# Stacked cross-attention, MLP, quantised self-attention and gated feed-forward layers

A Trainium2 kernel in raw Bass, and a series of changes to it. Each change is traced through the code, then its result is given.

The kernel keeps the input resident in `X` as 16 tiles of 128 rows, loaded in four chunks of four tiles, and takes it through three chained cross-attention layers, an MLP, a quantised self-attention layer, a quantised cross-attention layer and a gated feed-forward layer. Each engine has its own program in one block. The tensor engine transposes and multiplies into PSUM, the scalar engine evacuates PSUM and runs the activations, the vector engine does maxima, normalisations and residuals, and gpsimd does powers and probability scaling. Tile loops peel the first and last four tiles and run the middle ones in `Fori(1, NCH - 1)`, with work on later tiles started ahead. Named semaphores order the engines and the DMAs against one another; each group of input loads has a semaphore in `s_in`, which its readers wait on before the first use. The sync queue issues the weight and `X` loads, and later the round trip through `scratch` and the stores.

## The inputs

The reference program's inputs, by name, type and shape:

~~~text
x: float32 [2, 1024, 256]
ctx_1024: float32 [2, 77, 256]
mask_BxS2_bf1: bool [2, 77]
mask_BxS_ik0: int32 [2, 1024]
L0_xattn_Wq: float32 [256, 256]
L0_xattn_Wk: float32 [256, 256]
L0_xattn_Wv: float32 [256, 256]
L0_xattn_Wo: float32 [256, 256]
L0_xattn_g_q: float32 [256]
L0_xattn_g_c: float32 [256]
L0_xattn_g_out: float32 [256]
L1_xattn_Wq: float32 [256, 256]
L1_xattn_bq: float32 [256]
L1_xattn_Wk: float32 [256, 256]
L1_xattn_bk: float32 [256]
L1_xattn_Wv: float32 [256, 256]
L1_xattn_bv: float32 [256]
L2_xattn_Wq: float32 [256, 256]
L2_xattn_bq: float32 [256]
L2_xattn_Wk: float32 [256, 256]
L2_xattn_bk: float32 [256]
L2_xattn_Wv: float32 [256, 256]
L2_xattn_bv: float32 [256]
L2_xattn_Wo: float32 [256, 256]
L2_xattn_bo: float32 [256]
L2_xattn_W1: float32 [256, 1024]
L2_xattn_b1: float32 [1024]
L2_xattn_W2: float32 [1024, 256]
L2_xattn_b2: float32 [256]
L3_xattn_ln1_g: float32 [256]
L3_xattn_ln1_b: float32 [256]
L3_xattn_ln2_g: float32 [256]
L3_xattn_ln2_b: float32 [256]
L3_xattn_ln3_g: float32 [256]
L3_xattn_ln3_b: float32 [256]
L3_xattn_a1_wq: float32 [256, 256]
L3_xattn_a1_wk: float32 [256, 256]
L3_xattn_a1_wv: float32 [256, 256]
L3_xattn_a1_wo: float32 [256, 256]
L3_xattn_a1_bo: float32 [256]
L3_xattn_a2_wq: float32 [256, 256]
L3_xattn_a2_wk: float32 [256, 256]
L3_xattn_a2_wv: float32 [256, 256]
L3_xattn_a2_wo: float32 [256, 256]
L3_xattn_a2_bo: float32 [256]
L3_xattn_ff_w1: float32 [256, 2048]
L3_xattn_ff_b1: float32 [2048]
L3_xattn_ff_w2: float32 [1024, 256]
L3_xattn_ff_b2: float32 [256]
L3_xattn_d_q1: float32 [1]
L3_xattn_d_k1: float32 [1]
L3_xattn_d_v1: float32 [1]
L3_xattn_d_w1: float32 [1]
L3_xattn_d_q2: float32 [1]
L3_xattn_d_k2: float32 [1]
L3_xattn_d_v2: float32 [1]
L3_xattn_d_w2: float32 [1]
~~~

## The kernel

This version passes the check below. Parts that the changes do not touch are left out, as marked.

~~~python
from contextlib import ExitStack
import concourse.bass as bass
from concourse import mybir
ALU = mybir.AluOpType
ACT = mybir.ActivationFunctionType
F32 = mybir.dt.float32
F16 = mybir.dt.float16
BF16 = mybir.dt.bfloat16
I32 = mybir.dt.int32
U8 = mybir.dt.uint8
AX = mybir.AxisListType.X
P = 128
B, S, D, H, M = 2, 1024, 256, 16, 77
HD = D // H
DC = D // P
HH = H // DC
T = B * S // P
TB = S // P
CT = 4
R = CT * P
NCH = T // CT
CB = NCH // B
G = 4
NG = H // G
GS = 6
PIECES = [(0, 0, 0, GS), (1, 0, GS, HH - GS), (1, (HH - GS) * M, HH, 2 * GS - HH), (2, 0, 2 * GS, H - 2 * GS)]
SAB = 4
TS = 32
F2 = 4 * D
F3 = 8 * D
SCALE = HD ** -0.5
ROUND = 12582912.0
HROUND = 1024.0
NEG = -1e30
COLS = ["L0_xattn_g_q", "L0_xattn_g_c", "L1_xattn_bq", "L1_xattn_bk", "L2_xattn_bq", "L2_xattn_bk",
        "L3_xattn_ln1_g", "L3_xattn_ln1_b", "L3_xattn_ln2_g", "L3_xattn_ln2_b", "L3_xattn_ln3_g", "L3_xattn_ln3_b"]
COL_B1 = len(COLS)
COL_FB1 = COL_B1 + F2 // D
NCOL = COL_FB1 + F3 // D
ROWS = ["L0_xattn_g_out", "L1_xattn_bv", "L2_xattn_bv", "L2_xattn_bo", "L2_xattn_b2",
        "L3_xattn_a1_bo", "L3_xattn_a2_bo", "L3_xattn_ff_b2"]
DELTAS = ["L3_xattn_d_q1", "L3_xattn_d_k1", "L3_xattn_d_v1", "L3_xattn_d_w1",
          "L3_xattn_d_q2", "L3_xattn_d_k2", "L3_xattn_d_v2", "L3_xattn_d_w2"]
WEIGHTS = ["L0_xattn_Wk", "L0_xattn_Wv", "L1_xattn_Wk", "L1_xattn_Wv", "L2_xattn_Wk", "L2_xattn_Wv",
# ... lines 45 to 47 left out
def program(nc, a, out, scratch):
    with ExitStack() as ctx:
        def sb(name, shape, dt=F32):
            return ctx.enter_context(nc.sbuf_tensor(name, shape, dt))
        def ps(name, shape, dt=F32):
            return ctx.enter_context(nc.psum_tensor(name, shape, dt))
        def sem(name):
            return ctx.enter_context(nc.semaphore(name))
        X = sb("X", [P, T, D])
# ... lines 57 to 59 left out
        W = {n: spare[:, i * DC * D:(i + 1) * DC * D].rearrange("p (k n) -> p k n", k=DC) for i, n in enumerate(WEIGHTS[0:8])}
        for n in WEIGHTS[8:]:
            W[n] = sb("w_" + n, [P, a[n].shape[0] // P, a[n].shape[1]])
        WT = {n: sb("wt_" + n, [P, DC, D]) for n in ("L1_xattn_Wq",)}
# ... lines 64 to 66 left out
        FW1 = big[:].rearrange("p (k n) -> p k n", k=DC)
        rows = {n: sb("row_" + n, [P, D]) for n in ROWS}
        delta = sb("delta", [P, 8])
        inv = sb("inv", [P, 8])
        sim_scale = sb("sim_scale", [P, 2])
        out_scale = sb("out_scale", [P, 2])
        tmp2 = sb("tmp2", [P, 2])
        vecs = sb("vecs", [NCOL, D])
        cols = sb("cols", [P, DC, NCOL])
        ident = sb("ident", [P, P])
        ident16 = sb("ident16", [P, P], F16)
# ... lines 78 to 80 left out
        keep = sb("keep", [P, T])
        keep_i = sb("keep_i", [T, P], I32)
        keep_r = sb("keep_r", [T, P])
        kmask_u = sb("kmask_u", [P, B, M], U8)
        kmask = sb("kmask", [P, B, M])
        kbias = sb("kbias", [1, B, GS, M], BF16)
        ones16 = sb("ones16", [1, P], BF16)
# ... lines 88 to 94 left out
        KT = [sb(f"KT{i}", [P, DC, B * M]) for i in range(4)]
        VS = [sb(f"VS{i}", [M, B, D]) for i in range(3)]
        V3 = sb("V3", [M, B, D], BF16)
        VC = sb("VC", [M, H, TS])
        VC16 = sb("VC16", [M, H, TS], BF16)
        KBN = B * DC * HH * M
        kq = sb("kq", [P, 2 * KBN])
        KB = [kq[:, i * KBN:(i + 1) * KBN].rearrange("p (b k h m) -> p b k h m", b=B, k=DC, h=HH) for i in range(2)]
# ... lines 103 to 112 left out
        XT = sb("XT", [P, DC, R])
        AT1 = sb("AT1", [P, DC, R])
        QT = sb("QT", [P, DC, R])
        GL = QT
        vt = QT[0:M, 0, :]
        def stage(u):
            return (QT[:], AT1[:], QTr[:].rearrange("p (k j) c q -> p k (j c q)", k=2))[u // 2][:, u % 2, :]
        E = sb("E", [P, 2, H * M])
        ET_space = sb("ET", [P, NG, G * P])
        ET = ET_space[0:M]
# ... lines 123 to 128 left out
        OT = sb("OT", [P, DC, P])
# ... lines 130 to 138 left out
        QM = et_all[:, 0:S].bitcast(BF16).rearrange("p (h q) -> p h q", h=H)
        PT = et_all[:, S:2 * S].bitcast(BF16).rearrange("p (i n) -> p i n", i=2)
        EX = spare.rearrange("p (i n) -> p i n", i=SAB)
        E4 = [E[:, 0, :], E[:, 1, :], spare[:, 0:H * M], spare[:, H * M:2 * H * M]]
        e_all = E[:].rearrange("p i n -> p (i n)")
        RN = e_all[:, 0:SAB * S // 2].bitcast(F16).rearrange("p (i n) -> p i n", i=SAB)
# ... lines 145 to 149 left out
        SP = ps("SP", [P, NG, 512])
        TP = ps("TP", [P, 2, 512])
        MP = ps("MP", [P, 2, 512])
        TP16 = [TP[:, i, :].bitcast(F16) for i in range(2)]
        KV_BANKS = [MP, TP]
        WT_BANKS = [TP[:, 0, :], MP[:, 0, :], MP[:, 1, :]]
        block = ctx.enter_context(nc.Block())
        names = {}
        def sm_(name):
            if name not in names:
                names[name] = sem(name)
            return names[name]
        xrow = a["x"].rearrange("b s d -> (b s) d").rearrange("(t p) d -> p t d", p=P)
        orow = out.rearrange("b s d -> (b s) d").rearrange("(t p) d -> p t d", p=P)
        srow = scratch.rearrange("b m q -> b (m q)").rearrange("b (t p d) -> b p t d", p=P, d=D)
        def col(name, k):
            c = COLS.index(name) if isinstance(name, str) else name
            return cols[:, k, c:c + 1]
        s_in = {n: sm_("in_" + n) for n in ("ctx", "small", "kmask", "kv0", "kv", "wq1", "w0", "x", "w2", "wbig", "w3", "mask")}
        class Cross:
            def __init__(self, i, wq, wo, qcol, kb):
                self.i, self.wq, self.wo, self.kb = i, wq, wo, kb
                self.quant = i == 3
            SHARED = ("xn", "xtp", "xt", "qp", "q", "sp", "mx", "sub", "sum", "pr", "rn", "exp", "vc", "trp", "et", "pv", "ot")
            def s(self, name):
                return sm_(f"att_{name}" if name in self.SHARED else f"l{self.i}_{name}")
            def k(self, t):
                return self.i * T + t
        AHEAD = 2
        def row(x, t):
            if isinstance(t, int):
                return x[:, t, :]
            return x[:, bass.ds(t, 1), :].rearrange("p o d -> p (o d)")
        def one(x, t):
            return x[:, t:t + 1] if isinstance(t, int) else x[:, bass.ds(t, 1)]
        def tiles(eng, emit):
            for t in range(CT):
                emit(t, t)
            with eng.Fori(1, NCH - 1) as n:
                for r in range(CT):
                    emit(n * CT + r, r)
            for t in range(T - CT, T):
                emit(t, t % CT)
        def within(t, off):
            return not isinstance(t, int) or 0 <= t + off < T
        def neighbour(chain, c, t, r, off):
            if isinstance(t, int):
                c, u = c + (t + off) // T, (t + off) % T
                return (chain[c], u, u % CT) if 0 <= c < len(chain) else None
            return chain[c], t + off, (r + off) % CT
        L0 = Cross(0, W["L0_xattn_Wq"], W["L0_xattn_Wo"], None, KB[0])
        L1 = Cross(1, WT["L1_xattn_Wq"], None, None, KB[1])
        L2 = Cross(2, W["L2_xattn_Wq"], W["L2_xattn_Wo"], None, KB[0])
        L3 = Cross(3, W["L3_xattn_a2_wq"], W["L3_xattn_a2_wo"], None, KB3)
        CHAIN = [L0, L1, L2]
        @block.sync
        def _(sp):
            sp.dma_start(cx[:], a["ctx_1024"].rearrange("b m d -> m b d")).then_inc(s_in["ctx"], 16)
            def load(n, group):
                sp.dma_start(W[n][:], a[n].rearrange("(k p) n -> p k n", p=P)).then_inc(s_in[group], 16)
            for n in WEIGHTS[0:2]:
                load(n, "kv0")
            for c in range(NCH):
                sp.dma_start(X[:, c * CT:(c + 1) * CT, :], xrow[:, c * CT:(c + 1) * CT, :]).then_inc(s_in["x"], 16)
                if c == 0:
                    for n in ("L0_xattn_Wq", "L0_xattn_Wo"):
                        load(n, "w0")
            load("L1_xattn_Wq", "wq1")
            for n in WEIGHTS[2:8]:
                load(n, "kv")
            for n in ("L2_xattn_Wq", "L2_xattn_Wo"):
                sp.dma_start(W[n][:], a[n].rearrange("(k p) n -> p k n", p=P)).then_inc(s_in["w2"], 16)
            sp.dma_start(W1, a["L2_xattn_W1"].rearrange("(k p) n -> p k n", p=P)).then_inc(s_in["w2"], 16)
            sp.dma_start(W2, a["L2_xattn_W2"].rearrange("(k p) n -> p k n", p=P)).then_inc(s_in["w2"], 16)
            for n in WEIGHTS[13:]:
                sp.dma_start(W[n][:], a[n].rearrange("(k p) n -> p k n", p=P)).then_inc(s_in["w3"], 16)
            for c in range(NCH):
                b, h = c // CB, c % CB
                sp.wait_ge(L1.s("ot"), L1.k(CT * (c + 1)))
                sp.dma_start(scratch[b].rearrange("(k p) q -> p k q", p=P)[:, :, h * R:(h + 1) * R], AT1[:]).then_inc(sm_("at_out"), 16)
                if h == CB - 1:
                    sp.wait_ge(sm_("at_out"), 16 * (c + 1))
                    sp.dma_start(A2[:, b * TB:(b + 1) * TB, :], srow[b]).then_inc(sm_("a2_in"), 16)
            sp.wait_ge(sm_("m_yp"), T)
            sp.dma_start(FW1, a["L3_xattn_ff_w1"].rearrange("(k p) n -> p k n", p=P)).then_inc(s_in["wbig"], 16)
            for c in range(NCH):
                sp.wait_ge(sm_("f_x"), CT * (c + 1))
                sp.dma_start(orow[:, c * CT:(c + 1) * CT, :], X[:, c * CT:(c + 1) * CT, :]).then_inc(sm_("stored"), 16)
            sp.wait_ge(sm_("stored"), 16 * NCH)
        @block.gpsimd
        def _(pool):
# ... lines 241 to 263 left out
            def powers(ready, count, i, src, mean, eps, t0=0, t1=T):
                pool.wait_ge(ready, count)
                g.tensor_scalar(ms[i][:, t0:t1], src[:, t0:t1], mean, eps, ALU.mult, ALU.add)
                g.drain()
                g.tensor_tensor(rstd[i][:, t0:t1], ms[i][:, t0:t1], cst[:, t0:t1], ALU.pow).then_inc(sm_("rstd"), 1)
            def probabilities(L, t, r):
                e = E4[r].rearrange("p (h m) -> p h m", h=H)
                pool.wait_ge(L.s("pr"), L.k(t) + 1)
                if L.quant and within(t, -2):
                    pool.wait_ge(L.s("trp"), (L.k(t) - 1) * NG)
                mm = g.tensor_tensor(e, e, rec[:, r % 2, :].unsqueeze(2).broadcast_to((P, H, M)), ALU.mult)
                if L.quant:
                    g.drain()
# ... lines 277 to 280 left out
            def output_norm(L, t):
                if L is L0 and isinstance(t, int) and t == T - CT:
                    powers(sm_("ssz"), TB, 1, ssz, 1.0 / D, 1e-6, 0, TB)
                if L is L1 and isinstance(t, int) and t == 3:
                    powers(sm_("ssz"), T, 1, ssz, 1.0 / D, 1e-6, TB, T)
            for L in CHAIN:
                def tile(t, r, L=L):
                    output_norm(L, t)
                    probabilities(L, t, r)
                tiles(pool, tile)
            powers(sm_("mv0"), T, 2, mv[0][:, :, 1], 1.0, 1e-5)
            def sa_shift(t, h):
                i = h % 2
                pool.wait_ge(sm_("sa_max"), t * H + h + 1)
                g.tensor_tensor(nms[:, i:i + 1], nmx[:, i:i + 1], sim_scale[:, 0:1], ALU.mult).then_inc(sm_("sa_nms"), 1)
# ... lines 296 to 319 left out
        def _(pe):
            pe.wait_ge(sm_("ident"), 2)
            pe.wait_ge(s_in["small"], 16 * (len(COLS) + 2))
            for k in range(DC):
                pe.transpose(SP[:, 3, k * NCOL:(k + 1) * NCOL], vecs[:, k * P:(k + 1) * P], ident[0:NCOL, 0:NCOL])
            pe.wait_ge(s_in["ctx"], 16)
            for k in range(DC):
                for b in range(B):
# ... lines 328 to 355 left out
            def other_layers():
                pe.wait_ge(s_in["kv"], 16 * 6)
                pe.wait_ge(s_in["wq1"], 16)
                pe.wait_ge(sm_("kt"), 2)
                pe.wait_ge(sm_("vv"), 1)
# ... lines 361 to 376 left out
                pe.wait_ge(sm_("keep"), 1)
            pe.wait_ge(s_in["kv0"], 32)
            keys_and_values(0)
            pe.wait_ge(s_in["w0"], 32)
            def query_transposes(L, t, r):
                pe.wait_ge(L.s("xn"), L.k(t) + 1)
                for k in range(DC):
                    mm = pe.transpose(TP[:, 1, k * P:(k + 1) * P], xn[:, r, k * P:(k + 1) * P], ident[:])
                mm.then_inc(L.s("xtp"), 1)
            def query_projection(L, t, half):
                if L is L2 and half == 0 and isinstance(t, int) and t == 0:
                    pe.wait_ge(s_in["w2"], 64)
                if half == 0:
                    pe.wait_ge(L.s("xt"), L.k(t) + 1)
# ... lines 391 to 397 left out
            def scores(L, t, r, half):
# ... lines 399 to 414 left out
                if half:
                    mm.then_inc(L.s("sp"), 1)
            def heads_of(g):
                return [g // 2 * HH + 2 * q + g % 2 for q in range(G)]
# ... lines 419 to 449 left out
            def cross(chain):
                for t in range(AHEAD + 1):
                    query_transposes(chain[0], t, t)
                    query_projection(chain[0], t, 0)
                    query_projection(chain[0], t, 1)
                for t in range(AHEAD):
                    scores(chain[0], t, t, 0)
                    scores(chain[0], t, t, 1)
                if chain is CHAIN:
                    other_layers()
                def tile(c, t, r):
                    L = chain[c]
                    ahead, fresh, before = (neighbour(chain, c, t, r, off) for off in (AHEAD, AHEAD + 1, -1))
                    if ahead:
                        scores(*ahead, 0)
                    if fresh:
                        query_transposes(*fresh)
                    if ahead:
                        scores(*ahead, 1)
                    e_transposes(L, t, r, 0)
                    if fresh:
                        pe.wait_ge(L.s("xt"), fresh[0].k(fresh[1]) + 1)
                    e_transposes(L, t, r, 1)
                    if fresh:
                        query_projection(*fresh[:2], 0)
                    values(L, t, r, 0)
                    e_transposes(L, t, r, 2)
                    if fresh:
                        query_projection(*fresh[:2], 1)
                    values(L, t, r, 1)
                    e_transposes(L, t, r, 3)
                    if before:
                        project_out(*before[:2])
                    values(L, t, r, 2)
                    values(L, t, r, 3)
                for c in range(len(chain)):
                    tiles(pe, lambda t, r, c=c: tile(c, t, r))
                project_out(chain[-1], T - 1)
# ... lines 488 to 500 left out
            def chunks(emit):
                emit(0)
                with pe.Fori(1, NCH - 1) as n:
                    emit(n)
                emit(NCH - 1)
            cross(CHAIN)
            def mlp_chunk(n):
# ... lines 508 to 510 left out
                for f in range(F2 // P):
# ... lines 512 to 515 left out
                    mm.then_inc(sm_("m_hp"), 1)
                if not (isinstance(n, int) and n == NCH - 1):
                    chunk_transposes(sm_("m_xn"), n + 2, sm_("m_xtp"))
                pe.wait_ge(sm_("m_h"), (n + 1) * (F2 // P))
                mlp_out(n, W2, sm_("m_x"), sm_("m_yp"))
            chunk_transposes(sm_("m_xn"), 1, sm_("m_xtp"))
            chunks(mlp_chunk)
            pe.wait_ge(s_in["w3"], 16 * len(WEIGHTS[13:]))
            pe.wait_ge(sm_("m_x"), T)
            def qkv_chunk(n):
                pe.wait_ge(sm_("a_xt"), DC * (n + 1))
                for u in range(3 * DC):
# ... lines 528 to 540 left out
                    mm.then_inc(sm_("a_p"), 1)
                if not (isinstance(n, int) and n == NCH - 1):
                    chunk_transposes(sm_("a_xn"), n + 2, sm_("a_xtp"))
            chunk_transposes(sm_("a_xn"), 1, sm_("a_xtp"))
            chunks(qkv_chunk)
            pe.wait_ge(sm_("a_rd"), 6 * NCH)
            pe.wait_ge(sm_("a_q"), 6 * NCH)
            def sa_scores(b, t, h):
                k = t * H + h
# ... lines 550 to 580 left out
            def sa_out_projection(t):
                pe.wait_ge(sm_("sa_ot"), t + 1)
                for k in range(DC):
                    mm = pe.matmul(MP[:, 1, 0:D], OT[:, k, :], W["L3_xattn_a1_wo"][:, k, :], start=k == 0, stop=k == DC - 1)
                mm.then_inc(sm_("sa_yp"), 1)
# ... lines 586 to 612 left out
            cross([L3])
            pe.wait_ge(s_in["wbig"], 16)
            def ff_chunk(n):
                pe.wait_ge(sm_("f_xt"), DC * (n + 1))
                if isinstance(n, int) and n == 0:
                    pe.wait_ge(L3.s("z"), T)
                for f in range(F2 // P):
                    for half in (1, 0):
                        if not isinstance(n, int) or n or f >= 2:
                            pe.wait_ge(sm_("f_h" if half == 0 else "f_g"), n * (F2 // P) + f - 1)
                        for k in range(DC):
                            mm = pe.matmul(SP[:, 2 * (f % 2) + half, :], FW1[:, k, half * F2 + f * P:half * F2 + (f + 1) * P], XT[:, k, :],
                                           start=k == 0, stop=k == DC - 1)
                        mm.then_inc(sm_("f_hp"), 1)
                if not (isinstance(n, int) and n == NCH - 1):
                    chunk_transposes(sm_("f_xn"), n + 2, sm_("f_xtp"))
                pe.wait_ge(sm_("f_h"), (n + 1) * (F2 // P))
                mlp_out(n, W["L3_xattn_ff_w2"], sm_("f_x"), sm_("f_yp"))
            chunk_transposes(sm_("f_xn"), 1, sm_("f_xtp"))
            chunks(ff_chunk)
        @block.scalar
        def _(act):
            s = nc.scalar
            for i, n in enumerate(COLS):
                act.dma_start(vecs[i:i + 1, :], a[n].rearrange("(o d) -> o d", o=1)).then_inc(s_in["small"], 16)
            act.dma_start(vecs[COL_B1:COL_FB1, :], a["L2_xattn_b1"].rearrange("(o d) -> o d", d=D)).then_inc(s_in["small"], 16)
            act.dma_start(vecs[COL_FB1:NCOL, :], a["L3_xattn_ff_b1"].rearrange("(o d) -> o d", d=D)).then_inc(s_in["small"], 16)
            act.dma_start(kmask_u[:], a["mask_BxS2_bf1"].rearrange("(o b) m -> o b m", o=1).broadcast_to((P, B, M))).then_inc(s_in["kmask"], 16)
            for i, n in enumerate(DELTAS):
                act.dma_start(delta[:, i:i + 1], a[n].rearrange("(o d) -> o d", o=1).broadcast_to((P, 1))).then_inc(s_in["mask"], 16)
            act.dma_start(keep_i[:], a["mask_BxS_ik0"].rearrange("b s -> (b s)").rearrange("(t p) -> t p", p=P)).then_inc(s_in["mask"], 16)
            for n in ROWS:
                act.dma_start(rows[n][:], a[n].rearrange("(o d) -> o d", o=1).broadcast_to((P, D))).then_inc(s_in["mask"], 16)
            act.wait_ge(s_in["ctx"], 16)
            for b in range(B):
                s.activation(cn[:, b, :], cx[:, b, :], ACT.Square, accum_out=css[:, b:b + 1]).then_inc(sm_("css"), 1)
            act.wait_ge(sm_("cT_p"), 1)
            s.activation(cols[:].rearrange("p k n -> p (k n)"), SP[:, 3, 0:DC * NCOL], ACT.Copy).then_inc(sm_("cols"), 1)
            s.activation(cT[:].rearrange("p k n -> p (k n)"), MP[:, 0, 0:DC * B * M], ACT.Copy).then_inc(sm_("cT"), 1)
            act.wait_ge(sm_("cols"), 1)
            act.wait_ge(sm_("cT_p"), 2)
            for k in range(DC):
                s.activation(cnT[:, k, :], MP[:, 1, k * B * M:(k + 1) * B * M], ACT.Copy, scale=col("L0_xattn_g_c", k)).then_inc(sm_("cT"), 1)
            act.wait_ge(sm_("cst"), 5)
            def evacuate_keys(i):
                act.wait_ge(sm_("kt_p"), i + 1)
                for h in range(DC):
                    src = KV_BANKS[i % 2][:, 0, h * B * M:(h + 1) * B * M]
                    if i == 0:
                        mm = s.activation(KT[i][:, h, :], src, ACT.Copy)
                    elif i == 3:
                        mm = s.activation(KT[i][:, h, :], src, ACT.Identity, scale=inv[:, 5:6], bias=cst[:, T:T + 1])
                    else:
                        mm = s.activation(KT[i][:, h, :], src, ACT.Relu if i == 1 else ACT.Identity, bias=col(f"L{i}_xattn_bk", h))
                    mm.then_inc(sm_("kt"), 1)
            def square_input(t):
                if t >= 2:
                    act.wait_ge(sm_("ss"), t - 1)
                s.activation(junk[:, t % 2, :], X[:, t, :], ACT.Square, accum_out=ss[:, t:t + 1]).then_inc(sm_("ss"), 1)
            def other_layers():
                for i, dst in enumerate((WT["L1_xattn_Wq"], W["L1_xattn_Wk"], W["L1_xattn_Wv"])):
                    act.wait_ge(sm_("wt_p"), i + 1)
                    s.activation(dst[:].rearrange("p k n -> p (k n)"), WT_BANKS[i], ACT.Copy).then_inc(sm_("wt"), 1)
                act.wait_ge(s_in["x"], 16 * NCH)
                for t in range(TB, T):
                    square_input(t)
                evacuate_keys(1)
                evacuate_keys(2)
                act.wait_ge(sm_("inv"), 1)
                evacuate_keys(3)
                act.wait_ge(sm_("keep_p"), 1)
                s.activation(keep[:], MP[:, 0, 0:T], ACT.Copy).then_inc(sm_("keep"), 1)
            evacuate_keys(0)
            def evacuate_xt(ready, ready_n, done, scale=None, bias=None):
                act.wait_ge(ready, ready_n)
                for k in range(DC):
                    if scale is None:
                        mm = s.activation(XT[:, k, :], TP[:, k, :], ACT.Copy)
                    elif bias is None:
# ... lines 692 to 720 left out
            def evacuate_output(L, t, r):
                act.wait_ge(L.s("pv"), L.k(t) + 1)
                src = MP[:, 0, 0:DC * P].rearrange("p (k n) -> p k n", k=DC)
                if L.i != 1:
                    s.activation(OT[:], src, ACT.Copy, scale=out_scale[:, 1:2] if L.quant else 1.0).then_inc(L.s("ot"), 1)
                    return
                if r == 0 and within(t, -CT):
                    act.wait_ge(sm_("at_out"), t * (16 // CT))
                s.activation(AT1[:, :, r * P:(r + 1) * P], src, ACT.Copy).then_inc(L.s("ot"), 1)
            def exponentials(L, t, r):
                act.wait_ge(L.s("sub"), L.k(t) + 1)
                scale = one(keep, t) if L.i == 1 else {0: SCALE, 2: SCALE, 3: sim_scale[:, 1:2]}[L.i]
                s.activation(E4[r], E4[r], ACT.Exp, scale=scale).then_inc(L.s("exp"), 1)
            def square(t, r):
                if within(t, -2):
                    act.wait_ge(sm_("ssz"), t - 1)
                act.wait_ge(L0.s("z"), t + 1)
                s.activation(junk[:, r % 2, :], row(X, t), ACT.Square, accum_out=one(ssz, t)).then_inc(sm_("ssz"), 1)
            def cross(chain):
                for t in range(AHEAD + 1):
                    evacuate_input(chain[0], t)
                    evacuate_queries(chain[0], t, t)
                for t in range(AHEAD - 1):
                    exponentials(chain[0], t, t)
                if chain is CHAIN:
                    other_layers()
                def tile(c, t, r):
                    L = chain[c]
                    ahead, fresh, before, done = (neighbour(chain, c, t, r, off) for off in (AHEAD - 1, AHEAD + 1, -1, -2))
                    if ahead:
                        exponentials(*ahead)
                    if before:
                        evacuate_output(*before)
                    if fresh:
                        evacuate_input(*fresh[:2])
                    for g in range(NG):
                        act.wait_ge(L.s("trp"), L.k(t) * NG + g + 1)
                        if L.quant:
                            s.activation(ET16[:, g, :], TP16[g % 2][0:M, 0:G * P], ACT.Copy, bias=-HROUND).then_inc(L.s("et"), 1)
                        else:
                            s.activation(ET[:, g, :], TP[0:M, g % 2, :], ACT.Copy).then_inc(L.s("et"), 1)
                        if g == 2 and fresh:
                            evacuate_queries(*fresh)
                    if done and done[0] is L0:
                        square(*done[1:])
                for c in range(len(chain)):
                    tiles(act, lambda t, r, c=c: tile(c, t, r))
                evacuate_output(chain[-1], T - 1, CT - 1)
            act.wait_ge(s_in["x"], 16 * NCH)
            for t in range(TB):
                square_input(t)
            cross(CHAIN)
            act.wait_ge(sm_("ssz"), T)
            def act_chunks(emit):
                emit(0)
                with act.Fori(1, NCH - 1) as n:
                    emit(n)
                emit(NCH - 1)
            def mlp_chunk(n):
                for f in range(F2 // P):
                    act.wait_ge(sm_("m_hp"), n * (F2 // P) + f + 1)
                    s.activation(hT[:, f, :], SP[:, f % 4, :], ACT.Gelu_apprx_tanh, bias=col(COL_B1 + f // DC, f % DC)).then_inc(sm_("m_h"), 1)
                if not (isinstance(n, int) and n == NCH - 1):
                    evacuate_xt(sm_("m_xtp"), n + 2, sm_("m_xt"))
            evacuate_xt(sm_("m_xtp"), 1, sm_("m_xt"))
            act_chunks(mlp_chunk)
            def qkv_chunk(n):
                for u in range(3 * DC):
# ... lines 789 to 792 left out
                    s.activation(stage(u), bank, ACT.Identity, scale=inv[:, u // DC:u // DC + 1], bias=cst[:, T:T + 1]).then_inc(sm_("a_rd"), 1)
                if not (isinstance(n, int) and n == NCH - 1):
                    evacuate_xt(sm_("a_xtp"), n + 2, sm_("a_xt"), "L3_xattn_ln1_g", "L3_xattn_ln1_b")
            evacuate_xt(sm_("a_xtp"), 1, sm_("a_xt"), "L3_xattn_ln1_g", "L3_xattn_ln1_b")
# ... lines 797 to 805 left out
            def sa_evacuate_output(t):
                act.wait_ge(sm_("sa_otp"), t + 1)
                s.activation(OT[:].rearrange("p k n -> p (k n)"), MP[:, 1, 0:DC * P], ACT.Copy).then_inc(sm_("sa_ot"), 1)
# ... lines 809 to 817 left out
            def ff_chunk(n):
                for f in range(F2 // P):
                    act.wait_ge(sm_("f_hp"), (n * (F2 // P) + f) * 2 + 1)
                    if not isinstance(n, int) or n or f >= 2:
                        act.wait_ge(sm_("f_h"), n * (F2 // P) + f - 1)
                    s.activation(GL[:, f % 2, :], SP[:, 2 * (f % 2) + 1, :], ACT.Gelu, bias=col(COL_FB1 + 4 + f // DC, f % DC)).then_inc(sm_("f_g"), 1)
                if not (isinstance(n, int) and n == NCH - 1):
                    evacuate_xt(sm_("f_xtp"), n + 2, sm_("f_xt"), "L3_xattn_ln3_g", "L3_xattn_ln3_b")
            evacuate_xt(sm_("f_xtp"), 1, sm_("f_xt"), "L3_xattn_ln3_g", "L3_xattn_ln3_b")
            act_chunks(ff_chunk)
        @block.vector
        def _(dve):
            v = nc.vector
            chain = [0]
            def link(ins):
                chain[0] += 1
                ins.then_inc(sm_("dve_chain"), 1)
                dve.wait_ge(sm_("dve_chain"), chain[0])
# ... lines 836 to 840 left out
            mm.then_inc(sm_("cn"), 1)
            dve.wait_ge(s_in["kmask"], 16)
            link(v.tensor_copy(kmask[:], kmask_u[:]))
            link(v.tensor_reduce(anykey[:], kmask[:], AX, ALU.max))
            link(v.tensor_scalar(kbias[:], kmask[0:1].unsqueeze(2).broadcast_to((1, B, GS, M)), -1.0, -NEG, ALU.add, ALU.mult))
            def block_diagonal(i, dst, part=None):
                dve.wait_ge(sm_("kt"), DC * (i + 1))
                for b in range(B):
                    for k in range(DC):
                        if part not in (None, b * DC + k):
                            continue
                        mm = v.tensor_tensor(dst[:, b, k], KT[i][:, k, b * M:(b + 1) * M].unsqueeze(1).broadcast_to((P, HH, M)),
                                             head_of[:].unsqueeze(2).broadcast_to((P, HH, M)), ALU.mult)
                mm.then_inc(sm_("kb"), 1)
            def unround(dst, src, wait, hi=127.0, lo=-128.0):
                wait(v.tensor_scalar(src, src, -ROUND, lo, ALU.add, ALU.max))
                return v.tensor_scalar(dst, src, hi, None, ALU.min)
            def context_values(i):
                dve.wait_ge(sm_("vv_p"), i + 1)
                src = KV_BANKS[i % 2][0:M, 1, :].rearrange("p (b d) -> p b d", b=B)
                if i < 3:
# ... lines 862 to 867 left out
                    for b in range(B):
                        mm = v.tensor_tensor(dst[:, b], src[:, b], rows[f"L{i}_xattn_bv"][0:M], ALU.add)
                    if i == 1:
                        link(mm)
# ... lines 872 to 876 left out
            def other_layers():
                dve.wait_ge(s_in["mask"], 16 * (len(DELTAS) + 1 + len(ROWS)))
                link(v.reciprocal(inv[:], delta[:]))
                link(v.tensor_scalar(inv[:, 3:4], inv[:, 3:4], 0.0, None, ALU.max))
                v.tensor_scalar(inv[:, 7:8], inv[:, 7:8], 0.0, None, ALU.max).then_inc(sm_("inv"), 1)
                dve.wait_ge(sm_("inv"), 1)
                link(v.tensor_tensor(tmp2[:], delta[:, 0:8:4], delta[:, 1:8:4], ALU.mult))
                link(v.tensor_scalar(sim_scale[:], tmp2[:], SCALE, None, ALU.mult))
                link(v.tensor_tensor(out_scale[:], delta[:, 2:8:4], delta[:, 3:8:4], ALU.mult))
                link(v.tensor_copy(keep_r[:], keep_i[:]))
                v.tensor_scalar(keep_r[:], keep_r[:], 0.0, SCALE, ALU.not_equal, ALU.mult).then_inc(sm_("keep_r"), 1)
                for i in range(1, 4):
# ... lines 889 to 894 left out
            def split(x):
                y = x.rearrange("p (h m) -> p h m", h=H)
                return [(SP[:, 0:2, 0:GS * M].rearrange("p g (h m) -> p g h m", h=GS),
                         y[:, 0:2 * GS, :].rearrange("p (g h) m -> p g h m", g=2)),
                        (SP[:, 2, 0:(H - 2 * GS) * M].rearrange("p (h m) -> p h m", m=M), y[:, 2 * GS:H, :])]
            def max_and_shift(L, t, r):
                dve.wait_ge(L.s("sp"), L.k(t) + 1)
                m = mx[:, r % 2, :]
                ms_ = [m[:, 0:2 * GS].rearrange("p (g h) -> p g h", g=2), m[:, 2 * GS:H]]
# ... lines 904 to 907 left out
                for (src, dst), d in zip(split(E4[r]), ms_):
                    mm = v.tensor_tensor(dst, src, d.unsqueeze(d.ndim).broadcast_to(tuple(dst.shape)), ALU.subtract)
                mm.then_inc(L.s("sub"), 1)
            def chunk_values(L, t):
# ... lines 912 to 921 left out
            def residual(L, t):
                dve.wait_ge(L.s("yp"), t + 1)
                v.tensor_tensor(row(X, t), MP[:, 1, 0:D], row(X, t), ALU.add).then_inc(L.s("z"), 1)
# ... lines 925 to 938 left out
            def clip_probabilities(t, r):
                dve.wait_ge(L3.s("rn"), L3.k(t) + 1)
                v.tensor_scalar(E16[:, r % 2, :], E16[:, r % 2, :], HROUND + 255.0, None, ALU.min).then_inc(L3.s("clip"), 1)
            def query_input(L, t, r):
# ... lines 943 to 947 left out
                elif L.i == 1:
                    v.scalar_tensor_tensor(out=xn[:, r, :], in0=x, scalar=one(rstd[1], t), in1=rows["L0_xattn_g_out"][:],
                                           op0=ALU.mult, op1=ALU.mult).then_inc(L.s("xn"), 1)
                    v.drain()
                    v.tensor_copy(x, xn[:, r, :]).then_inc(sm_("x1"), 1)
                elif L.i == 2:
                    v.tensor_tensor(xn[:, r, :], row(A2, t), x, ALU.add).then_inc(L.s("xn"), 1)
                    dve.wait_ge(L.s("xn"), L.k(t) + 1)
                    v.tensor_tensor(x, xn[:, r, :], rows["L2_xattn_bo"][:], ALU.add)
                else:
                    v.tensor_scalar(xn[:, r, :], x, one(mv[1][:, :, 0], t), one(rstd[3], t), ALU.subtract, ALU.mult).then_inc(L.s("xnn"), 1)
                    dve.wait_ge(L.s("xnn"), t + 1)
                    v.tensor_tensor(x, x, rows["L3_xattn_a2_bo"][:], ALU.add).then_inc(L.s("xn"), 1)
            def quantise_queries(t, r):
                dve.wait_ge(L3.s("qe"), t + 1)
                v.tensor_scalar(QTr[:, r], QTr[:, r], -ROUND, -128.0, ALU.add, ALU.max).then_inc(L3.s("qc"), 1)
                dve.wait_ge(L3.s("qc"), t + 1)
                v.tensor_scalar(QT2[:, r], QTr[:, r], 127.0, None, ALU.min).then_inc(L3.s("q"), 1)
            def statistics(t, r, i):
                v.drain()
                v.bn_stats(bst[:, r % 2, :], row(X, t))
                v.drain()
                v.bn_aggr(mvt[:, r % 2, :], bst[:, r % 2, :])
                v.drain()
                v.tensor_copy(row(mv[i], t), mvt[:, r % 2, :]).then_inc(sm_(f"mv{i}"), 1)
            def cross(chain):
                def inputs(L, t, r):
                    if L is L0 and not isinstance(t, int) and r == 0:
                        dve.wait_ge(sm_("rstd"), 2)
                    if L is L1:
                        if isinstance(t, int) and t == 0:
                            dve.wait_ge(sm_("rstd"), 3)
                        if not isinstance(t, int) and r == 0:
                            dve.wait_ge(sm_("rstd"), 4)
                    if L is L2:
                        if isinstance(t, int) and t == 0:
                            dve.wait_ge(sm_("a2_in"), 16)
                            dve.wait_ge(sm_("x1"), T)
                        if not isinstance(t, int) and r == 0:
                            dve.wait_ge(sm_("a2_in"), 16 * B)
                    query_input(L, t, r)
                first = chain[0]
                for t in range(AHEAD + 2):
                    inputs(first, t, t % CT)
                if first.quant:
                    for t in range(AHEAD + 1):
                        quantise_queries(t, t)
                for t in range(AHEAD):
                    max_and_shift(first, t, t)
                if chain is CHAIN:
                    other_layers()
                chunk_values(first, 0)
                head_sums(first, 0, 0)
                def finish(L, t, r):
                    if L.wo is not None:
                        residual(L, t)
                    if L.quant:
                        statistics(t, r, 2)
                def tile(c, t, r):
                    L = chain[c]
                    done, after, ahead, fresh, new = (neighbour(chain, c, t, r, off) for off in (-2, 1, AHEAD, AHEAD + 1, AHEAD + 2))
                    if r == 0 and (c or within(t, -1)):
                        chunk_values(L, t)
                    if done:
                        finish(*done)
                    if new:
                        inputs(*new)
                    if L.quant:
                        clip_probabilities(t, r)
                    if ahead:
                        max_and_shift(*ahead)
                    if after:
                        head_sums(*after)
                    if L.quant and fresh:
                        quantise_queries(*fresh[1:])
                    if isinstance(t, int) and L is L0 and t < CT:
                        block_diagonal(1, KB[1], r)
                    if isinstance(t, int) and L is L0 and t >= CT:
                        block_diagonal(3, KB3, r)
                    if isinstance(t, int) and L is L1 and t < CT:
                        block_diagonal(2, KB[0], r)
                for c in range(len(chain)):
                    tiles(dve, lambda t, r, c=c: tile(c, t, r))
                finish(chain[-1], T - 2, CT - 2)
                finish(chain[-1], T - 1, CT - 1)
            def dve_chunks(emit):
                emit(0)
                with dve.Fori(1, NCH - 1) as n:
                    emit(n)
                emit(NCH - 1)
            def chunk_of(x, n):
                return x[:, n * CT:(n + 1) * CT, :] if isinstance(n, int) else x[:, bass.ds(n * CT, CT), :]
            dve.wait_ge(s_in["x"], 16 * NCH)
            dve.wait_ge(sm_("rstd"), 1)
            cross(CHAIN)
            def mlp_input(n):
                if not isinstance(n, int) or n:
                    dve.wait_ge(sm_("m_xtp"), n)
                v.tensor_copy(xn[:], chunk_of(X, n)).then_inc(sm_("m_xn"), 1)
                dve.wait_ge(sm_("m_xn"), n + 1)
                v.tensor_tensor(chunk_of(X, n), xn[:], rows["L2_xattn_b2"][:].unsqueeze(1).broadcast_to((P, CT, D)), ALU.add).then_inc(sm_("m_xb"), 1)
            def mlp_chunk(n):
                dve.wait_ge(sm_("m_xb"), n + 1)
                if not (isinstance(n, int) and n == NCH - 1):
                    mlp_input(n + 1)
                for j in range(CT):
                    t = n * CT + j
                    dve.wait_ge(sm_("m_yp"), t + 1)
# ... lines 1056 to 1067 left out
            def qkv_chunk(n):
                if not (isinstance(n, int) and n == NCH - 1):
                    qkv_input(n + 1)
                for u in range(3 * DC):
# ... lines 1072 to 1086 left out
            dve_chunks(qkv_chunk)
            dve.wait_ge(sm_("a_q"), 6 * NCH)
            def sa_mask(t, half):
                v.tensor_tensor(QM[:, half * HH:(half + 1) * HH, :],
                                QT1[:, half, bass.ds(t * P, P)].unsqueeze(1).broadcast_to((P, HH, P)),
                                head_of16[:].unsqueeze(2).broadcast_to((P, HH, P)), ALU.mult).then_inc(sm_("sa_qm"), 1)
            def sa_max(t, h):
                dve.wait_ge(sm_("sa_sp"), t * H + h + 1)
                v.tensor_reduce(nmx[:, h % 2:h % 2 + 1], SP[:, 2 * (h % 2):2 * (h % 2) + 2, :].rearrange("p a n -> p (a n)"), AX,
                                ALU.max, negate=True).then_inc(sm_("sa_max"), 1)
            def sa_reciprocal(t, h):
                dve.wait_ge(sm_("sa_exp"), t * H + h + 1)
                v.reciprocal(rrec[:, h % SAB:h % SAB + 1], rsum[:, h % SAB:h % SAB + 1]).then_inc(sm_("sa_rec"), 1)
# ... lines 1100 to 1110 left out
            def sa_bias(t):
                v.tensor_tensor(row(X, t), row(X, t), rows["L3_xattn_a1_bo"][:], ALU.add).then_inc(sm_("sa_b"), 1)
            def sa_residual(t):
                dve.wait_ge(sm_("sa_yp"), t + 1)
                dve.wait_ge(sm_("sa_b"), t + 1)
                v.tensor_tensor(row(X, t), MP[:, 1, 0:D], row(X, t), ALU.add).then_inc(sm_("sa_x"), 1)
            def sa_statistics(t, i):
                statistics(t, i, 1)
# ... lines 1119 to 1158 left out
            def ff_input(n):
# ... lines 1160 to 1165 left out
                dve.wait_ge(sm_("f_xn"), n + 1)
                v.tensor_tensor(chunk_of(X, n), chunk_of(X, n), rows["L3_xattn_ff_b2"][:].unsqueeze(1).broadcast_to((P, CT, D)), ALU.add).then_inc(sm_("f_xb"), 1)
            def ff_chunk(n):
                for f in range(F2 // P):
                    dve.wait_ge(sm_("f_hp"), (n * (F2 // P) + f) * 2 + 2)
                    dve.wait_ge(sm_("f_g"), n * (F2 // P) + f + 1)
                    v.scalar_tensor_tensor(out=hT[:, f, :], in0=SP[:, 2 * (f % 2), :], scalar=col(COL_FB1 + f // DC, f % DC), in1=GL[:, f % 2, :],
                                           op0=ALU.add, op1=ALU.mult).then_inc(sm_("f_h"), 1)
                    if f == 1 and not (isinstance(n, int) and n == NCH - 1):
# ... lines 1175 to 1184 left out
def kernel(**inputs):
# ... lines 1186 to 1191 left out
    for name, value in inputs.items():
# ... lines 1193 to 1196 left out
        aps[name] = nc.dram_tensor("in_" + name, v.shape, _mybir.dt.from_np(v.dtype), kind="ExternalInput").ap()
    out = nc.dram_tensor("out_0", (B, S, D), F32, kind="ExternalOutput").ap()
    scratch = nc.dram_tensor("scratch", (B, D, S), F32, kind="Internal").ap()
# ... lines 1200 to 1203 left out
~~~

## The check

Each version is built for the chip and then run in the instruction-level simulator with its race detector on. The run must end, and the outputs must be finite and agree with the reference within bounds. A version can fail by a data race (a PSUM bank conflict among them), a semaphore race, a deadlock, NaN or inf, wrong values, a read of memory that it has not written, or a refusal by the build. The simulator fills memory that was never written with NaN and refuses most reads of bytes that still belong to an earlier tile.

## Change 1, to the kernel above

~~~diff
--- before.py
+++ after.py
@@ -165,7 +165,7 @@
         def col(name, k):
             c = COLS.index(name) if isinstance(name, str) else name
             return cols[:, k, c:c + 1]
-        s_in = {n: sm_("in_" + n) for n in ("ctx", "small", "kmask", "kv0", "kv", "wq1", "w0", "x", "w2", "wbig", "w3", "mask")}
+        s_in = {n: sm_("in_" + n) for n in ("ctx", "small", "kmask", "kv0", "kv", "wq1", "w0", "x", "x_rest", "w2", "wbig", "w3", "mask")}
         class Cross:
             def __init__(self, i, wq, wo, qcol, kb):
                 self.i, self.wq, self.wo, self.kb = i, wq, wo, kb
@@ -207,16 +207,26 @@
             sp.dma_start(cx[:], a["ctx_1024"].rearrange("b m d -> m b d")).then_inc(s_in["ctx"], 16)
             def load(n, group):
                 sp.dma_start(W[n][:], a[n].rearrange("(k p) n -> p k n", p=P)).then_inc(s_in[group], 16)
+            for i, n in enumerate(COLS):
+                sp.dma_start(vecs[i:i + 1, :], a[n].rearrange("(o d) -> o d", o=1)).then_inc(s_in["small"], 16)
+            sp.dma_start(vecs[COL_B1:COL_FB1, :], a["L2_xattn_b1"].rearrange("(o d) -> o d", d=D)).then_inc(s_in["small"], 16)
+            sp.dma_start(vecs[COL_FB1:NCOL, :], a["L3_xattn_ff_b1"].rearrange("(o d) -> o d", d=D)).then_inc(s_in["small"], 16)
+            sp.dma_start(kmask_u[:], a["mask_BxS2_bf1"].rearrange("(o b) m -> o b m", o=1).broadcast_to((P, B, M))).then_inc(s_in["kmask"], 16)
             for n in WEIGHTS[0:2]:
                 load(n, "kv0")
             for c in range(NCH):
-                sp.dma_start(X[:, c * CT:(c + 1) * CT, :], xrow[:, c * CT:(c + 1) * CT, :]).then_inc(s_in["x"], 16)
-                if c == 0:
+                sp.dma_start(X[:, c * CT:(c + 1) * CT, :], xrow[:, c * CT:(c + 1) * CT, :]).then_inc(s_in["x" if c < CB else "x_rest"], 16)
+                if c == CB - 1:
                     for n in ("L0_xattn_Wq", "L0_xattn_Wo"):
                         load(n, "w0")
             load("L1_xattn_Wq", "wq1")
             for n in WEIGHTS[2:8]:
                 load(n, "kv")
+            for i, n in enumerate(DELTAS):
+                sp.dma_start(delta[:, i:i + 1], a[n].rearrange("(o d) -> o d", o=1).broadcast_to((P, 1))).then_inc(s_in["mask"], 16)
+            sp.dma_start(keep_i[:], a["mask_BxS_ik0"].rearrange("b s -> (b s)").rearrange("(t p) -> t p", p=P)).then_inc(s_in["mask"], 16)
+            for n in ROWS:
+                sp.dma_start(rows[n][:], a[n].rearrange("(o d) -> o d", o=1).broadcast_to((P, D))).then_inc(s_in["mask"], 16)
             for n in ("L2_xattn_Wq", "L2_xattn_Wo"):
                 sp.dma_start(W[n][:], a[n].rearrange("(k p) n -> p k n", p=P)).then_inc(s_in["w2"], 16)
             sp.dma_start(W1, a["L2_xattn_W1"].rearrange("(k p) n -> p k n", p=P)).then_inc(s_in["w2"], 16)
@@ -633,16 +643,6 @@
         @block.scalar
         def _(act):
             s = nc.scalar
-            for i, n in enumerate(COLS):
-                act.dma_start(vecs[i:i + 1, :], a[n].rearrange("(o d) -> o d", o=1)).then_inc(s_in["small"], 16)
-            act.dma_start(vecs[COL_B1:COL_FB1, :], a["L2_xattn_b1"].rearrange("(o d) -> o d", d=D)).then_inc(s_in["small"], 16)
-            act.dma_start(vecs[COL_FB1:NCOL, :], a["L3_xattn_ff_b1"].rearrange("(o d) -> o d", d=D)).then_inc(s_in["small"], 16)
-            act.dma_start(kmask_u[:], a["mask_BxS2_bf1"].rearrange("(o b) m -> o b m", o=1).broadcast_to((P, B, M))).then_inc(s_in["kmask"], 16)
-            for i, n in enumerate(DELTAS):
-                act.dma_start(delta[:, i:i + 1], a[n].rearrange("(o d) -> o d", o=1).broadcast_to((P, 1))).then_inc(s_in["mask"], 16)
-            act.dma_start(keep_i[:], a["mask_BxS_ik0"].rearrange("b s -> (b s)").rearrange("(t p) -> t p", p=P)).then_inc(s_in["mask"], 16)
-            for n in ROWS:
-                act.dma_start(rows[n][:], a[n].rearrange("(o d) -> o d", o=1).broadcast_to((P, D))).then_inc(s_in["mask"], 16)
             act.wait_ge(s_in["ctx"], 16)
             for b in range(B):
                 s.activation(cn[:, b, :], cx[:, b, :], ACT.Square, accum_out=css[:, b:b + 1]).then_inc(sm_("css"), 1)
@@ -673,7 +673,7 @@
                 for i, dst in enumerate((WT["L1_xattn_Wq"], W["L1_xattn_Wk"], W["L1_xattn_Wv"])):
                     act.wait_ge(sm_("wt_p"), i + 1)
                     s.activation(dst[:].rearrange("p k n -> p (k n)"), WT_BANKS[i], ACT.Copy).then_inc(sm_("wt"), 1)
-                act.wait_ge(s_in["x"], 16 * NCH)
+                act.wait_ge(s_in["x_rest"], 16 * (NCH - CB))
                 for t in range(TB, T):
                     square_input(t)
                 evacuate_keys(1)
@@ -766,7 +766,7 @@
                 for c in range(len(chain)):
                     tiles(act, lambda t, r, c=c: tile(c, t, r))
                 evacuate_output(chain[-1], T - 1, CT - 1)
-            act.wait_ge(s_in["x"], 16 * NCH)
+            act.wait_ge(s_in["x"], 16 * CB)
             for t in range(TB):
                 square_input(t)
             cross(CHAIN)
@@ -1037,7 +1037,7 @@
                 emit(NCH - 1)
             def chunk_of(x, n):
                 return x[:, n * CT:(n + 1) * CT, :] if isinstance(n, int) else x[:, bass.ds(n * CT, CT), :]
-            dve.wait_ge(s_in["x"], 16 * NCH)
+            dve.wait_ge(s_in["x"], 16 * CB)
             dve.wait_ge(sm_("rstd"), 1)
             cross(CHAIN)
             def mlp_input(n):
~~~

The change moves the small, mask-byte and row loads from the scalar queue to the sync queue, loads W0 after the second X chunk, and counts the later X chunks on a new semaphore, x_rest. Two things are to be checked: whether vector reads of X tiles from TB on are ordered behind x_rest through rstd, and whether every wait on a regrouped or moved load keeps a reachable, complete count.

Chunks 0 and 1 hold tiles 0 to 7 and add 32 to `x`; chunks 2 and 3 hold tiles 8 to 15 and add 32 to `x_rest`. The vector prologue calls `inputs` for tiles 0 to 3, and the peeled tiles 0 to 3 call it for 4 to 7. Tile 8 comes at `n` = 1, `r` = 0, after the `rstd` wait for 2. Before that loop `block_diagonal(1, KB[1], r)` has also waited for `kt` >= 4. The third and fourth `kt` increments come from `evacuate_keys(1)`, which follows `act.wait_ge(s_in["x_rest"], 16 * (NCH - CB))` on the scalar queue. This chain alone puts vector reads from `TB` on behind both late loads.

The `small` loads number 12 + 2, giving the 224 awaited; `kmask` has one for 16, `w0` two for 32, and `mask` 8 + 1 + 8 for 272. `x` and `x_rest` have two each, for waits of 32. Each wait equals its group's whole sum, so it proves every load. The sync queue's first wait, on `L1.s("ot")`, stands after all of them, so every count is reachable.

Verdict: it passes the check.

Result: the version passed the check.

## Change 2, to the kernel above

~~~diff
--- before.py
+++ after.py
@@ -766,7 +766,7 @@
                 for c in range(len(chain)):
                     tiles(act, lambda t, r, c=c: tile(c, t, r))
                 evacuate_output(chain[-1], T - 1, CT - 1)
-            act.wait_ge(s_in["x"], 16 * NCH)
+            act.wait_ge(s_in["x"], 16 * CB)
             for t in range(TB):
                 square_input(t)
             cross(CHAIN)
~~~

The change lowers the scalar engine's wait on s_in["x"] before its first square_input calls from 16 * NCH to 16 * CB. Two things are to be checked: whether s_in["x"] reaching 16 * CB proves that the first CB chunk loads into X have landed, and whether square_input for tiles TB to T runs behind a wait that covers the remaining chunks.

Four loads of `X` each add 16 to `s_in["x"]`, 64 in all, and the sync queue issues them with no wait between them. The first `square_input` calls read tiles 0 to 7, which are chunks 0 and 1. The Trainium skill, on its page "DMA: Bandwidth & Descriptors", states that a 128-partition transfer runs on 16 engines, each adding one when its own share has landed, and that two DMAs in flight on one semaphore can fill each other's count.

With `CB` = 2 the wait asks for 32. Eight engines that have finished all four loads supply 8 x 4 = 32 while the other eight have landed nothing. Increments of chunks 2 and 3 can therefore meet `act.wait_ge(s_in["x"], 16 * CB)` in place of those of chunks 0 and 1.

In `other_layers`, `act.wait_ge(s_in["x"], 16 * NCH)` precedes `for t in range(TB, T):`. Its 64 is the sum of all four loads, so the later squares are covered. The fault is the early wait: a semaphore race, and on a chip the squares could read rows of `X` not yet loaded.

Verdict: it fails with a semaphore race.

Result: the version failed with a semaphore race.

~~~text
SemaphoreRace: Activation (I-6311) waits for semaphore $107 in_x >= 32, which can be met by SP (I-55) (incremented it to 16), SP (I-58) (incremented it to 32) and also by SP (I-59) (incremented it to 48), SP (I-60) (incremented it to 64): on hardware the wait may pass after either.
~~~

## Change 3, to the kernel above

~~~diff
--- before.py
+++ after.py
@@ -1037,7 +1037,7 @@
                 emit(NCH - 1)
             def chunk_of(x, n):
                 return x[:, n * CT:(n + 1) * CT, :] if isinstance(n, int) else x[:, bass.ds(n * CT, CT), :]
-            dve.wait_ge(s_in["x"], 16 * NCH)
+            dve.wait_ge(s_in["x"], 16 * CB)
             dve.wait_ge(sm_("rstd"), 1)
             cross(CHAIN)
             def mlp_input(n):
~~~

The change lowers the vector engine's wait on s_in["x"] ahead of cross(CHAIN) from 16 * NCH to 16 * CB. Two things are to be checked: whether a wait for 16 * CB identifies a definite set of finished loads while all NCH loads increment s_in["x"], and whether the rstd waits order every vector access to X in query_input behind the load of its chunk.

All `NCH` = 4 chunk loads add 16 to `s_in["x"]`, and the sync queue issues them without a wait between them. The lowered vector wait asks for 32 out of 64. The Trainium skill's page "DMA: Bandwidth & Descriptors" says that an intermediate value does not tell which bytes have landed, since engines finish their shares independently. Chunks 2 and 3 can supply part of the 32 in place of chunks 0 and 1, so `dve.wait_ge(s_in["x"], 16 * CB)` has no definite set of increments behind it. That is a semaphore race at this line.

The next line is `dve.wait_ge(sm_("rstd"), 1)`. `powers` raises `rstd` on the gpsimd queue after waiting for its sums. The scalar engine forms the sums of squares over `X` in `square_input` and `square`, both placed after its own unchanged `act.wait_ge(s_in["x"], 16 * NCH)`, and 64 is all four loads. The vector accesses in `query_input` thus stand behind complete loads. Only the simulator's rule on ambiguous waits is broken; a chip would not read stale `X` here, but the check refuses the wait.

Verdict: it fails with a semaphore race.

Result: the version failed with a semaphore race.

~~~text
SemaphoreRace: DVE (I-8018) waits for semaphore $107 in_x >= 32, which can be met by SP (I-55) (incremented it to 16), SP (I-58) (incremented it to 32) and also by SP (I-59) (incremented it to 48), SP (I-60) (incremented it to 64): on hardware the wait may pass after either.
~~~
